# A change to a kernel

A Trainium2 kernel in raw Bass. Each change is traced through the code before it is run; then its result is given, and at the end why.

## The inputs

The reference program's inputs, by name, type and shape:

~~~text
x: float32 [8, 128, 128]
ctx_768: float32 [8, 128, 96]
L0_attn_W_in: float32 [128, 684]
L0_attn_W_out: float32 [256, 128]
L0_attn_dt_bias: float32 [4]
L0_attn_D_param: float32 [4]
L0_attn_Bn_g: float32 [64]
L0_attn_Bn_b: float32 [64]
L0_attn_Cn_g: float32 [64]
L0_attn_Cn_b: float32 [64]
L0_xattn_w_q: float32 [128, 1024]
L0_xattn_w_kv: float32 [96, 2048]
L0_xattn_w_out: float32 [1024, 128]
L0_xattn_b_out: float32 [128]
L0_ffn_w1: float32 [8, 512, 128]
L0_ffn_w2: float32 [8, 128, 256]
L0_ffn_router_w: float32 [8, 128]
L1_attn_W_qkv: float32 [384, 128]
L1_attn_b_qkv: float32 [384]
L1_attn_W_out: float32 [128, 128]
L1_attn_b_out: float32 [128]
L1_xattn_Wq: float32 [128, 1024]
L1_xattn_Wk: float32 [96, 1024]
L1_xattn_Wv: float32 [96, 1024]
L1_xattn_Wo: float32 [1024, 128]
L1_xattn_bo: float32 [128]
L1_xattn_q_down: float32 [128, 32]
L1_xattn_q_up: float32 [32, 1024]
L1_xattn_q_alpha: float32 [1]
L1_xattn_k_down: float32 [96, 32]
L1_xattn_k_up: float32 [32, 1024]
L1_xattn_k_alpha: float32 [1]
L1_xattn_v_down: float32 [96, 32]
L1_xattn_v_up: float32 [32, 1024]
L1_xattn_v_alpha: float32 [1]
L1_xattn_o_down: float32 [1024, 32]
L1_xattn_o_up: float32 [32, 128]
L1_xattn_o_alpha: float32 [1]
L1_xattn_Wk_ipa: float32 [96, 1024]
L1_xattn_Wv_ipa: float32 [96, 1024]
L1_ffn_w_router: float32 [128, 8]
L1_ffn_w_gating: float32 [128, 8]
L1_ffn_w_gate: float32 [8, 128, 512]
L1_ffn_w_up: float32 [8, 128, 512]
L1_ffn_w_down: float32 [8, 512, 128]
~~~

## The kernel

This version passes the check below. Parts that the changes do not touch are left out, as marked.

~~~python
from contextlib import ExitStack
import numpy as np
import concourse.bass as bass
from concourse import mybir
F32 = mybir.dt.float32
BF16 = mybir.dt.bfloat16
F32R = mybir.dt.float32r
ALU = mybir.AluOpType
ACT = mybir.ActivationFunctionType
AX = mybir.AxisListType.X
P = 128
NB = 8
# ... lines 13 to 37 left out
    def wait(self, n=None):
# ... lines 39 to 46 left out
class Program:
    def __init__(self, nc, ctx, early_ctx, cross0_ctx, a, out):
# ... lines 49 to 65 left out
        self.in_sem = {n: ctx.enter_context(nc.semaphore(f"{n}_in")) for n in (
            "w_in", "ssm_par", "w_out", "sel", "fold0", "cross0", "self", "cross1", "low_rank", "image")}
# ... lines 68 to 182 left out
    upper, strict, after = (sb(n, [P, P]) for n in ("upper", "strict", "after"))
# ... lines 184 to 213 left out
    def tensor_transposes(self, pe):
        self.pg.wait_loads(pe, "fold0")
        for t in range(NT):
            mm = self.pg.nc.tensor.transpose(self.g_ps[t // 4][:, (t % 4) * P:(t % 4) * P + DC], self.wv[:, t * P:(t + 1) * P],
                                             self.pg.ident[0:DC, 0:DC])
            if t % 4 == 3:
                mm.then_inc(self.wvt_ready, 1)
# ... lines 221 to 302 left out
class MixSteps:
    NI = NB * IPA
    def __init__(self, pg, ctx, start, last_banks):
# ... lines 306 to 312 left out
        uses = ["down", "q0", "q1", "k0", "k1", "v0", "v1", "o0", "o1", "wq_t0", "image", "K00", "wq_t1", "K01", "x", "Q00",
# ... lines 314 to 319 left out
        self.before = {u: uses[i - 2] for i, u in enumerate(uses) if i >= 2 and u not in self.own_bank}
# ... lines 321 to 349 left out
    def tensor_image(self, pe):
        self.free_bank(pe, "image")
        self.pg.wait_loads(pe, "image")
        for k in range(2):
            for t in range(NT):
                mm = self.pg.nc.tensor.matmul(self.bank("image")[:, (NT * k + t) * self.NI:(NT * k + t + 1) * self.NI],
# ... lines 356 to 444 left out
    def scalar_image(self, act):
        act.wait_ge(self.ready, self.made["image"])
        act.wait_ge(self.zeroed, 2)
        for k in range(2):
            for g in range(2):
                rows = slice(64 * g, 64 * g + 64)
                ins = self.pg.nc.scalar.copy(self.img2[k][rows, :, g, :], self.bank("image")[rows, NT * k * self.NI:NT * (k + 1) * self.NI].rearrange(
# ... lines 452 to 561 left out
def state_space_project(pg, fold0, zx, br, logd, past, now, upper, strict, after):
# ... lines 563 to 565 left out
    with ExitStack() as ctx:
        (var_ready, rstd_ready, xn_ready, xt_ready, xt_copied, zx_ready, small_ready, zx_copied,
         small_copied, bc_var_ready, bc_rstd_ready, masks0, masks_done, order_sem, sp_in, sp_exp, sp_one, sp_ln, sg_done,
         phase_in, phase_ready, trig_in, trig_done, adt_ready, dec_done, shift_in, shifted, silu_done, sel_done) = pg.sems("sp", (
            "var_ready rstd_ready xn_ready xt_ready xt_copied zx_ready small_ready zx_copied "
# ... lines 571 to 636 left out
        def _(pe):
# ... lines 638 to 643 left out
            for b in range(NB):
                pe.wait_ge(xt_copied, b // 4 + 1)
# ... lines 646 to 676 left out
        def _(act):
            for h in range(2):
                fold0.scalar_context(act, h)
            for h in range(2):
                act.wait_ge(xt_ready, 4 * h + 4)
                nc.scalar.copy(xt[:, 4 * h:4 * h + 4, :].rearrange("p b l -> p (b l)"),
                               pg.bank[h][:, :]).then_inc(xt_copied, 1)
# ... lines 684 to 798 left out
def state_space_mix(pg, start, zx, br, logd, past, now, upper, strict, after):
    nc = pg.nc
    w_out = pg.ssm["w_out"]
    with ExitStack() as ctx:
        steps = MixSteps(pg, ctx, start, (pg.bank[2], pg.bank[3], pg.bank[0]))
# ... lines 804 to 832 left out
        def _(pe):
# ... lines 834 to 852 left out
            def turn(j, p, ahead, nxt):
# ... lines 854 to 861 left out
                if ahead:
# ... lines 863 to 870 left out
                if ahead:
# ... lines 872 to 882 left out
        def _(act):
# ... lines 884 to 894 left out
            def turn(j, p, ahead, nxt):
                if ahead:
# ... lines 897 to 900 left out
                if ahead:
# ... lines 902 to 907 left out
        def _(dve):
# ... lines 909 to 925 left out
            def turn(j, p, ahead, nxt):
# ... lines 927 to 935 left out
                if ahead:
# ... lines 937 to 984 left out
def load_image_weights(pg, sp, ipa):
    for k, c in enumerate("vk"):
        pg.load(sp, "image", ipa[k], pg.a[f"L1_xattn_W{c}_ipa"])
def cross_attention(pg, layer, side, ffn, start):
# ... lines 989 to 992 left out
    with ExitStack() as ctx:
# ... lines 994 to 1026 left out
        NG, LAST = len(groups), NB - 1
# ... lines 1028 to 1058 left out
        before = {u: max([count[v] for v in uses[:i] if bank_of(v) == bank_of(u)], default=0) for i, u in enumerate(uses)}
# ... lines 1060 to 1138 left out
        def _(pe):
# ... lines 1140 to 1142 left out
            def x_transpose(n):
                if n < NB:
                    free_bank(("x", n, 0))
                    pe.wait_ge(xn_ready, n + 1 - DONE)
                    mm = nc.tensor.transpose(proj[0][:, 0:P], xn[n % 2][:, :], pg.ident[:, :])
                    if n < 5 or not layer:
                        mm.then_inc(proj_ready, 1)
                elif layer:
                    free_bank(("f", n - 5, 0))
                if n >= 5 and layer:
                    ffn.tensor_transpose(pe, n - 5, proj[0][:, P:2 * P], proj_ready)
# ... lines 1154 to 1177 left out
            def project_k(n, h):
                free_bank(("k", n, h))
                for t in range(4):
                    mm = nc.tensor.matmul(proj[h][:, t * P:(t + 1) * P], w["k"][:, (4 * h + t) * P:(4 * h + t + 1) * P],
                                          pg.ctx_t[:, n, :], start=True, stop=True)
                mm.then_inc(proj_ready, 1)
# ... lines 1184 to 1272 left out
            for j in range(LAST):
                n, ahead = j + 1, j + 2
                scores(n, 0)
                scores_t(j, 0)
                if j == 0:
                    x_transpose(2)
                if layer and j == 0:
                    image_transpose(0)
                if ahead < NB:
                    project_q(ahead, 0)
                    project_q(ahead, 1)
# ... lines 1284 to 1292 left out
                if ahead < NB:
                    if layer:
                        image_scores(ahead)
                    project_k(ahead, 0)
                    project_k(ahead, 1)
                x_transpose(j + 3)
# ... lines 1299 to 1313 left out
            if layer:
                x_transpose(LAST + 3)
# ... lines 1316 to 1327 left out
        def _(act):
# ... lines 1329 to 1335 left out
            def copy_xt(n):
                if n < NB:
                    act.wait_ge(proj_ready, count["x", n, 0])
                    ins = nc.scalar.copy(xt[n % 2][:, :], proj[0][:, 0:P])
                    if n < 5 or not layer:
                        ins.then_inc(proj_read, 1)
                if n >= 5 and layer:
                    ffn.scalar_copy(act, n - 5, proj[0][:, P:2 * P], proj_ready, count["f", n - 5, 0], proj_read)
# ... lines 1344 to 1366 left out
            for j in range(LAST):
                n, ahead = j + 1, j + 2
                exp(j, 0)
                if j == 0:
                    copy_xt(2)
                if layer and j == 0:
                    copy_p2(0)
                if ahead < NB:
                    copy_q(ahead, 0)
                exp(j, 1)
                if ahead < NB:
                    copy_q(ahead, 1)
# ... lines 1379 to 1385 left out
                if ahead < NB:
                    copy_k(ahead, 0)
                    copy_k(ahead, 1)
                copy_xt(j + 3)
                copy_max(n)
                if layer:
                    copy_vo(n, 2)
                    if ahead < NB:
                        image_exp(ahead)
# ... lines 1395 to 1404 left out
            if layer:
                copy_xt(LAST + 3)
# ... lines 1407 to 1410 left out
        def _(dve):
            V = nc.vector
            def norm_stats(n):
                V.bn_stats(st[:, n, :], pg.x[:, n, :]).then_inc(norm_order, 1)
            def norm_aggregate(n):
                dve.wait_ge(norm_order, 2 * (n - DONE) + 1)
                V.bn_aggr(mv[:, n, :], st[:, n, :]).then_inc(norm_order, 1)
                dve.wait_ge(norm_order, 2 * (n - DONE) + 2)
                V.tensor_scalar(ve[:, n:n + 1], mv[:, n, 1:2], EPS, None, ALU.add).then_inc(var_ready, 1)
            def norm_apply(n):
                dve.wait_ge(rstd_ready, n + 1 - DONE)
                if n >= 2 + DONE:
                    dve.wait_ge(proj_ready, count["x", n - 2, 0])
                V.tensor_scalar(xn[n % 2][:, :], pg.x[:, n, :], mv[:, n, 0:1], rs[:, n:n + 1], ALU.subtract,
                                ALU.mult).then_inc(xn_ready, 1)
# ... lines 1426 to 1473 left out
            norm_stats(2)
            norm_aggregate(2)
# ... lines 1476 to 1478 left out
            norm_apply(2)
# ... lines 1480 to 1507 left out
            for j in range(LAST):
                n, ahead = j + 1, j + 2
                if j + 3 < NB:
                    norm_stats(j + 3)
                    norm_aggregate(j + 3)
# ... lines 1513 to 1520 left out
                if j + 3 < NB:
                    norm_apply(j + 3)
                if layer and ahead < NB:
                    image_shift(ahead)
# ... lines 1525 to 1533 left out
                if layer and ahead < NB:
                    image_softmax(ahead)
# ... lines 1536 to 1576 left out
    def tensor_transposes(self, pe, half):
        pe.wait_ge(self.vw_copied, 1)
        if half:
            pe.wait_ge(self.vt_copied, 1)
        for b in range(4 * half, 4 * half + 4):
            mm = self.pg.nc.tensor.transpose(self.vt_ps[0:NH * IPA, (b % 4) * P:(b % 4 + 1) * P],
                                             self.vwb[:, b, :, :].rearrange("p h k -> p (h k)"), self.pg.ident[:, :])
        mm.then_inc(self.vt_ready, 1)
# ... lines 1585 to 1595 left out
class FoldSteps:
# ... lines 1597 to 1613 left out
        self.before = {(u, b): ([v for v, c in last[:i] if c == b] or [None])[-1] for i, (u, b) in enumerate(last)}
# ... lines 1615 to 1731 left out
    def vector_fold(self, dve, k):
        for n in (2 * k, 2 * k + 1):
            dve.wait_ge(self.g_high_done, n + 1)
            self.pg.nc.vector.tensor_tensor(self.start.g_low[:, heads_of(n), :], self.product_bank(n), self.start.g_high[:, heads_of(n), :],
                                            ALU.subtract).then_inc(self.g_low_done, 1)
# ... lines 1737 to 1762 left out
def self_attention(pg, start):
# ... lines 1764 to 1768 left out
    LAST = NB - 1
    with ExitStack() as ctx:
        (wt_ready, zeroed, wt_copied, bias_scaled, var_ready, rstd_ready, norm_order, xn_ready, xt_ready, xt_copied,
         q_ready, k_ready, v_ready, q_copied, k_copied, v_added, s_ready, s_read, nm_ready, nmt_ready, nmt_copied,
         st_ready, bias_added, exp_done, av_ready, av_copied, avt_ready, rinv_done, o_done, ot_ready, ot_copied,
         out_ready, bo_added, x_done) = pg.sems("sa", (
            "wt_ready zeroed wt_copied bias_scaled var_ready rstd_ready norm_order xn_ready xt_ready xt_copied "
# ... lines 1776 to 1795 left out
        image = ImageProducts(pg, ctx)
        steps = FoldSteps(pg, start, (pg.bank[3], pg.bank[2]), (*score, q_ps))
# ... lines 1798 to 1835 left out
        def _(pe):
            def x_transpose(n):
                pe.wait_ge(xn_ready, n + 1)
                if n:
                    pe.wait_ge(q_copied, min(n, 2) if n < 3 else n)
                if n >= 4:
                    pe.wait_ge(nmt_copied, n - 2)
                nc.tensor.transpose(xt_ps, xn[n % 2][:, :], pg.ident[:, :]).then_inc(xt_ready, 1)
            def project_q(n):
                pe.wait_ge(xt_copied, n + 1)
# ... lines 1846 to 1852 left out
            def project_k(n):
                pe.wait_ge(k_copied, n)
                if n >= 3:
                    pe.wait_ge(o_done, n - 2)
                for t in range(T):
                    mm = nc.tensor.matmul(k_ps[:, t * P:(t + 1) * P], wqk[:, 1, 4 * t:4 * t + 4, :].rearrange("p c w -> p (c w)"),
                                          xt[n % 2][:, :], start=True, stop=True)
                mm.then_inc(k_ready, 1)
            def project_v(n):
                pe.wait_ge(v_added, n)
                if n >= 4:
                    pe.wait_ge(x_done, n - 3)
                nc.tensor.matmul(v_ps, xt[n % 2][:, :], wvo[:, 0, :], start=True, stop=True).then_inc(v_ready, 1)
            def scores(n, c0):
                if c0 == 0:
                    pe.wait_ge(q_copied, n + 1)
                    pe.wait_ge(k_copied, n + 1)
                for k in range(2):
                    if NCH * n + c0 + k >= 2:
                        pe.wait_ge(s_read, NCH * n + c0 + k - 1)
                    nc.tensor.matmul(score[k][:, :], pg.ident_bf[:, :], alibi_bf[:, c0 + k, :, :].rearrange("p r k -> p (r k)"),
                                     start=True, stop=False)
                for t in range(T):
                    for k in range(2):
                        mm = nc.tensor.matmul(score[k][:, t * P:(t + 1) * P], strip_bf(qt[n % 3], t, c0 + k),
                                              strip_bf(kt[n % 3], t, c0 + k), start=False, stop=(t == T - 1))
                        if t == T - 1:
                            mm.then_inc(s_ready, 1)
            def max_transpose(n):
                pe.wait_ge(nm_ready, 2 * n + 2)
                pe.wait_ge(xt_copied, min(n + 3, NB))
                if n:
                    pe.wait_ge(nmt_copied, n)
                nc.tensor.transpose(nmt_ps, nm[n % 2][:, :, :, :].rearrange("p r k h -> p (r k h)"), pg.ident_bf[:, :]).then_inc(nmt_ready, 1)
            def scores_t(j, c0):
                if c0 == 0:
                    pe.wait_ge(nmt_copied, j + 1)
                    if j:
                        pe.wait_ge(exp_done, NCH * j)
                    else:
                        pe.wait_ge(steps.g_low_done, 4)
                else:
                    pe.wait_ge(exp_done, NCH * j + 2)
                nc.tensor.matmul(score_t[0][:, :], pg.ident_bf[:, :], alibi_bf[:, c0, :, :].rearrange("p r k -> p (r k)"),
                                 start=True, stop=False)
                for t in range(T):
                    for k in range(2):
                        nc.tensor.matmul(score_t[k][:, t * P:(t + 1) * P], strip(kt[j % 3], t, c0 + k),
                                         strip(qt[j % 3], t, c0 + k), start=(k == 1 and t == 0), stop=False)
                for t in range(T):
                    for k in range(2):
                        rows = slice(32 * (c0 + k), 32 * (c0 + k) + 32)
                        mm = nc.tensor.matmul(score_t[k][:, t * P:(t + 1) * P], sel4[rows, 4 * t + c0 + k, :],
                                              nmt[j % 2][rows, :], start=False, stop=(t == T - 1))
                        if t == T - 1:
                            mm.then_inc(st_ready, 1)
            def values(j, c):
                if c == 0:
                    pe.wait_ge(v_added, j + 1)
                    if j:
                        pe.wait_ge(av_copied, j)
                    else:
                        pe.wait_ge(image.vt_copied, 2)
                pe.wait_ge(exp_done, NCH * j + c + 1)
                for t in range(T):
                    mm = nc.tensor.matmul(av[VW * t:VW * (t + 1), c * P:(c + 1) * P], v[j % 3][:, 4 * t + c, :], pt[:, c, t, :],
                                          start=True, stop=True)
                if c == NCH - 1:
                    mm.then_inc(av_ready, 1)
            def values_transpose(j):
                pe.wait_ge(av_copied, j + 1)
                pe.wait_ge(k_copied, min(j + 3, NB))
                for c in range(NCH):
                    mm = nc.tensor.transpose(avt[:, c * P:(c + 1) * P], av_sb[:, c * P:(c + 1) * P], pg.ident[:, :])
                mm.then_inc(avt_ready, 1)
            def out_transpose(j):
                pe.wait_ge(o_done, j + 1)
                pe.wait_ge(v_added, min(j + 4, NB))
                nc.tensor.transpose(ot_ps, on[:, :], pg.ident[:, :]).then_inc(ot_ready, 1)
            def project_out(j):
                pe.wait_ge(ot_copied, j + 1)
                if j:
                    pe.wait_ge(x_done, j)
                nc.tensor.matmul(out_ps, ot[:, :], wvo[:, 1, :], start=True, stop=True).then_inc(out_ready, 1)
            pg.wait_loads(pe, "self")
            for k in range(4):
                nc.tensor.transpose(score_t[0][:, k * P:(k + 1) * P], w_nat[:, k, :], pg.ident[:, :]).then_inc(wt_ready, 1)
            steps.tensor_values_t(pe, 0, wt_copied)
            image.tensor_keys(pe)
            steps.tensor_values_t(pe, 1, wt_copied)
            steps.tensor_keys(pe, 0, 0)
# ... lines 1944 to 1953 stand in the diff
            x_transpose(1)
            image.tensor_transposes(pe, 1)
            scores(0, 0)
            project_q(1)
            project_k(1)
# ... lines 1959 to 1964 stand in the diff
                scores(n, 0)
                scores_t(j, 0)
                if j:
# ... lines 1968 to 1974 stand in the diff
                    out_transpose(j - 1)
                values(j, 1)
# ... lines 1977 to 1983 stand in the diff
                values(j, 2)
                max_transpose(n)
                values(j, 3)
            scores_t(LAST, 0)
            steps.tensor_x(pe, s_read, NCH * NB)
            values_transpose(LAST - 1)
            steps.tensor_keys(pe, 1, 0)
            scores_t(LAST, 2)
            for c in range(2):
                values(LAST, c)
            steps.tensor_queries(pe, 0, 0)
            out_transpose(LAST - 1)
            steps.tensor_queries(pe, 0, 1)
            steps.tensor_keys(pe, 1, 1)
            steps.tensor_maxima(pe, 0)
            for c in range(2, NCH):
                values(LAST, c)
            project_out(LAST - 1)
            steps.tensor_queries(pe, 1, 0)
            values_transpose(LAST)
            steps.tensor_maxima(pe, 2)
            steps.tensor_queries(pe, 1, 1)
            out_transpose(LAST)
            for q in range(2):
                steps.tensor_values(pe, q)
            project_out(LAST)
            for q in range(2, 4):
                steps.tensor_values(pe, q)
        @block.scalar
        def _(act):
            def copy_xt(n):
                act.wait_ge(xt_ready, n + 1)
                if n >= 2:
                    act.wait_ge(v_ready, n - 1)
                nc.scalar.copy(xt[n % 2][:, :], xt_ps).then_inc(xt_copied, 1)
            def copy_q(n):
                act.wait_ge(q_ready, n + 1)
                for t in range(T):
                    ins = nc.scalar.activation(qt[n % 3][:, t, :], q_ps[:, t * P:(t + 1) * P], ACT.Identity, bias=bqk[:, 0, t:t + 1])
                ins.then_inc(q_copied, 1)
            def copy_max(n):
                act.wait_ge(nmt_ready, n + 1)
                nc.scalar.copy(nmt[n % 2][:, :], nmt_ps).then_inc(nmt_copied, 1)
            def exp(j, c):
                if c % 2:
                    act.wait_ge(bias_added, 2 * j + c // 2 + 1)
                    src = pre[c // 2][:, :]
                else:
                    act.wait_ge(st_ready, NCH * j + c + 1)
                    src = score_t[0][:, :]
                nc.scalar.activation(pt[:, c, :, :].rearrange("p r l -> p (r l)"), src, ACT.Exp).then_inc(exp_done, 1)
            act.wait_ge(wt_ready, 4)
            act.wait_ge(zeroed, 1)
            heads = lambda k: score_t[0][:, k * P:(k + 1) * P].rearrange("p (h w) -> p h w", w=W)
            nc.scalar.mul(wqk[:, 0, :, 0:W], heads(0), SCALE).then_inc(wt_copied, 1)
            nc.scalar.copy(wqk[:, 1, :, 0:W], heads(1)).then_inc(wt_copied, 1)
            nc.scalar.copy(wvo[:, :, :].rearrange("p t d -> p (t d)"), score_t[0][:, 2 * P:4 * P]).then_inc(wt_copied, 1)
            steps.scalar_values_t(act)
            image.scalar_keys(act)
            for h in range(2):
# ... lines 2044 to 2051 stand in the diff
            copy_xt(1)
            image.scalar_transposes(act, 1)
            copy_q(1)
            copy_xt(2)
            copy_max(0)
            def copy_ot(j):
                act.wait_ge(ot_ready, j + 1)
                nc.scalar.copy(ot[:, :], ot_ps).then_inc(ot_copied, 1)
            def copy_av(j):
                act.wait_ge(av_ready, j + 1)
                nc.scalar.copy(av_sb[:, :], av[:, :]).then_inc(av_copied, 1)
            for j in range(LAST):
                exp(j, 0)
                exp(j, 1)
                if j + 2 < NB:
                    copy_q(j + 2)
                if j:
                    copy_ot(j - 1)
                exp(j, 2)
                if j + 3 < NB:
                    copy_xt(j + 3)
                exp(j, 3)
                copy_max(j + 1)
                copy_av(j)
            exp(LAST, 0)
            steps.scalar_x(act)
            for c in range(1, NCH):
                exp(LAST, c)
            steps.scalar_queries(act, 0, 0)
            copy_ot(LAST - 1)
            steps.scalar_queries(act, 0, 1)
            copy_av(LAST)
            for h in range(2):
                steps.scalar_queries(act, 1, h)
            copy_ot(LAST)
            steps.scalar_values(act, 1)
            steps.scalar_values(act, 3)
        @block.vector
        def _(dve):
            V = nc.vector
            def norm_stats(n):
                dve.wait_ge(pg.moe_gathered[n], 32)
                for k in range(2):
                    if k:
                        dve.wait_ge(combined, 2 * n + k)
                    V.scalar_tensor_tensor(pg.x[:, n, :], gathered[:, n, k, :], pg.moe_weight[:, n, k:k + 1], pg.x[:, n, :], ALU.mult,
                                           ALU.add).then_inc(combined, 1)
                dve.wait_ge(combined, 2 * n + 2)
                V.bn_stats(st[:, n, :], pg.x[:, n, :]).then_inc(norm_order, 1)
            def norm_aggregate(n):
                dve.wait_ge(norm_order, 2 * n + 1)
                V.bn_aggr(mv[:, n, :], st[:, n, :]).then_inc(norm_order, 1)
                dve.wait_ge(norm_order, 2 * n + 2)
                V.tensor_scalar(ve[:, n:n + 1], mv[:, n, 1:2], EPS, None, ALU.add).then_inc(var_ready, 1)
            def norm_apply(n):
                dve.wait_ge(rstd_ready, n + 1)
                if n >= 2:
                    dve.wait_ge(xt_ready, n - 1)
                V.tensor_scalar(xn[n % 2][:, :], pg.x[:, n, :], mv[:, n, 0:1], rs[:, n:n + 1], ALU.subtract,
                                ALU.mult).then_inc(xn_ready, 1)
            def copy_k(n):
                dve.wait_ge(k_ready, n + 1)
                V.tensor_tensor(kt[n % 3][:, :, :], k_ps[:, :].rearrange("p (t k) -> p t k", t=T),
                                bc(bqk[:, 1, :].unsqueeze(2), [P, T, P]), ALU.add).then_inc(k_copied, 1)
            def add_v(n):
                dve.wait_ge(v_ready, n + 1)
                V.tensor_tensor(v[n % 3][:, :, 0:W], v_ps.rearrange("p (h w) -> p h w", w=W),
                                bqkv[:, 2 * D:3 * D].rearrange("p (h w) -> p h w", w=W), ALU.add).then_inc(v_added, 1)
            def row_max(n, c):
                dve.wait_ge(s_ready, NCH * n + c + 1)
                V.tensor_reduce(m[n % 2][:, c::NCH], score[c % 2][:, :].rearrange("p (h k) -> p h k", k=P), AX, ALU.max,
                                negate=True).then_inc(s_read, 1)
            def split_max(n):
                dve.wait_ge(s_read, NCH * n + NCH)
                if n >= 2:
                    dve.wait_ge(nmt_ready, n - 1)
                four = bc(m[n % 2][:, :].unsqueeze(1), [P, NCH, NH])
                V.tensor_copy(nm[n % 2][:, :, 0, :], four).then_inc(nm_ready, 1)
                dve.wait_ge(nm_ready, 2 * n + 1)
                V.tensor_tensor(nm[n % 2][:, :, 1, :], four, nm[n % 2][:, :, 0, :], ALU.subtract).then_inc(nm_ready, 1)
            def add_bias(j, c):
                dve.wait_ge(st_ready, NCH * j + c + 1)
                V.tensor_tensor(pre[c // 2][:, :], score_t[1][:, :], alibi[:, c // 2, :, :].rearrange("p r k -> p (r k)"),
                                ALU.add).then_inc(bias_added, 1)
            def normalise(j):
                dve.wait_ge(avt_ready, j + 1)
                src = avt[:, :].rearrange("p (c t e) -> p t c e", c=NCH, t=T)
                V.reciprocal(rinv[:, :].rearrange("p (t c) -> p t c", t=T), src[:, :, :, W]).then_inc(rinv_done, 1)
                dve.wait_ge(rinv_done, j + 1)
                if j:
                    dve.wait_ge(ot_ready, j)
                V.tensor_tensor(on[:, :].rearrange("p (t c w) -> p t c w", t=T, c=NCH), src[:, :, :, 0:W],
                                bc(rinv[:, :].rearrange("p (t c) -> p t c", t=T).unsqueeze(3), [P, T, NCH, W]),
                                ALU.mult).then_inc(o_done, 1)
            def add_out(j):
                dve.wait_ge(out_ready, j + 1)
                dve.wait_ge(bo_added, j + 1)
                V.tensor_tensor(pg.x[:, j, :], out_ps, pg.x[:, j, :], ALU.add).then_inc(x_done, 1)
# ... lines 2150 to 2171 stand in the diff
            row_max(0, 3)
            split_max(0)
            for j in range(NB):
                n = j + 1
                if j + 3 < NB:
                    norm_stats(j + 3)
                    norm_aggregate(j + 3)
                if n < NB:
                    row_max(n, 0)
                    row_max(n, 1)
                add_bias(j, 1)
                if j:
                    normalise(j - 1)
                if j + 2 < NB:
                    add_v(j + 2)
                if j + 3 < NB:
                    norm_apply(j + 3)
                if n < NB:
                    row_max(n, 2)
                    row_max(n, 3)
                    split_max(n)
                if j == LAST:
                    steps.vector_keys(dve, 1, 0)
                add_bias(j, 3)
                if j == LAST:
                    steps.vector_keys(dve, 1, 1)
                    steps.vector_maxima(dve, 0)
                if j:
                    add_out(j - 1)
                if j + 2 < NB:
                    copy_k(j + 2)
                if j == LAST - 2:
                    steps.vector_stats(dve, x_done)
                if j == LAST - 1:
                    steps.vector_apply(dve)
            normalise(LAST)
            steps.vector_maxima(dve, 2)
            steps.vector_values(dve, 0)
            add_out(LAST)
            steps.vector_values(dve, 2)
class FeedForward:
    EARLY = NB - 2
    def __init__(self, pg, layer, ctx, side):
        self.pg, self.layer = pg, layer
        nc = pg.nc
        self.K = 2 if layer else 1
        self.FT = FT = 4 if layer else 2
        F = FT * P
        (self.router_in, self.norm_order, self.var_ready, self.rstd_ready, self.xn_ready, self.xt_ready, self.xt_copied,
         self.low_ready, self.router_t_ready, self.router_t_copied, self.lg_ready, self.lg_read, self.sub_done, self.e_done,
         self.ones_done, self.lower_done, self.order_sem) = pg.sems(f"rt{layer}", (
            "weights_in norm_order var_ready rstd_ready xn_ready xt_ready xt_copied low_ready weights_transposed weights_copied "
            "logits_ready logits_read shifted exp_done ones_done lower_done order"))
        (self.w_in_even, self.w_in_odd, self.wt_ready, self.down_copied, self.w_high, self.w_low, self.gu_ready, self.act_done,
         self.h_done, self.y_ready, self.x_done) = pg.sems(f"ex{layer}", (
            "even_weights_in odd_weights_in weights_transposed down_copied weights_high weights_low gate_up_ready "
            "act_done h_done y_ready x_done"))
        sb = lambda n, s, dt=F32: pg.sbuf(f"ff{layer}_{n}", s, dt, ctx=ctx, side=side)
        two = lambda n, s, dt=F32: [sb(f"{n}{p}", s, dt) for p in range(2)]
        self.st, self.mv, self.ve, self.rs = sb("st", [P, NB, 6]), sb("mv", [P, NB, 2]), sb("ve", [P, NB]), sb("rs", [P, NB])
        self.xn, self.xt = two("xn", [P, D]), sb("xt", [P, NB, P])
        self.xs = [sb(f"xt_{n}", [P, NB * P], F32R) for n in ("high", "low")]
        self.w_router, self.w_nat = sb("w_router", [P, self.K * NE]), sb("w_nat", [NE, D])
        self.down = two("down", [P, FT, D])
        if layer:
            self.gate_up = two("gate_up", [P, 2, F])
        else:
            self.w1, self.w2, self.w32 = two("w1", [P, 2 * FT, D]), two("w2", [P, F]), sb("w32", [P, 2, F])
        self.high, self.low = [sb("high0", [P, 2, F], F32R)], [sb("low0", [P, 2, F], F32R)]
    def sync_load(self, sp, e):
        a, p = self.pg.a, e % 2
        w_in = (self.w_in_even, self.w_in_odd)[p]
        if self.layer:
            sp.dma_start(self.gate_up[p][:, 0, :], a["L1_ffn_w_gate"][e]).then_inc(w_in, 16)
            sp.dma_start(self.gate_up[p][:, 1, :], a["L1_ffn_w_up"][e]).then_inc(w_in, 16)
            sp.dma_start(self.down[p][:, :, :], a["L1_ffn_w_down"][e].rearrange("(t p) d -> p t d", p=P)).then_inc(w_in, 16)
        else:
            sp.dma_start(self.w1[p][:, :, :], a["L0_ffn_w1"][e].rearrange("(t p) d -> p t d", p=P)).then_inc(w_in, 16)
            sp.dma_start(self.w2[p][:, :], a["L0_ffn_w2"][e]).then_inc(w_in, 16)
    def wait_weights(self, eng, e):
# ... lines 2252 to 2272 left out
    def vector_apply(self, dve, b):
        dve.wait_ge(self.rstd_ready, b + 1)
        if b >= 2:
            dve.wait_ge(self.xt_copied, b - 1)
# ... lines 2277 to 2281 left out
    def scalar_copy(self, act, b, src, ready, count, read):
        act.wait_ge(ready, count)
        self.pg.nc.scalar.copy(self.xt[:, b, :], src).then_inc(self.xt_copied, 1)
        self.pg.nc.scalar.copy(self.xs[0][:, b * P:(b + 1) * P], src).then_inc(read, 1)
    def gpsimd_low(self, pool, b, read, count):
        pool.wait_ge(self.xt_copied, b + 1)
# ... lines 2288 to 2371 left out
    def tensor(self, pe, last_sum):
# ... lines 2373 to 2378 left out
        down_copied, lg_read, lg_ready, late_copied, xt_copied, low_ready = (
            self.down_copied, self.lg_read, self.lg_ready, self.late_copied, self.xt_copied, self.low_ready)
# ... lines 2381 to 2580 left out
class SparseFeedForward:
# ... lines 2582 to 2585 left out
    def __init__(self, pg, ctx, side):
# ... lines 2587 to 2595 left out
        (self.xt_ready, self.xt_copied, self.w_copied, self.gate_ready, self.up_ready, self.silu_done, self.ht_done, self.y_ready,
         self.y_copied) = pg.sems("ex0", (
            "xt_ready xt_copied w_copied gate_ready up_ready silu_done ht_done y_ready y_copied"))
# ... lines 2599 to 2607 left out
        self.chosen, self.mask, self.before = sb("chosen", [P, NB, 2, NE]), sb("mask", [P, NB, NE], BF16), sb("before", [P, NB, NE], BF16)
# ... lines 2609 to 2780 left out
    def tensor(self, pe, exp_done):
# ... lines 2782 to 2808 left out
        def x_transpose(i):
            pe.wait_ge(self.tile_in[i % self.IN], 16 * (i // self.IN + 1))
            if i >= 2:
                pe.wait_ge(self.xt_copied, i - 1)
            nc.tensor.transpose(self.xt_ps[i % 2][:, 0:P], self.x_in[i % self.IN], pg.ident[:, :]).then_inc(self.xt_ready, 1)
        def hidden(i):
            pe.wait_ge(self.xt_copied, i + 1)
# ... lines 2816 to 2834 left out
        x_transpose(0)
        for i in range(self.TILES + 1):
            if i + 1 < self.TILES:
                x_transpose(i + 1)
# ... lines 2839 to 2842 left out
    def scalar(self, act):
# ... lines 2844 to 2865 left out
        def copy_x(i):
# ... lines 2867 to 2869 left out
            nc.scalar.copy(self.x_t[i % 2], self.xt_ps[i % 2][:, 0:P]).then_inc(self.xt_copied, 1)
# ... lines 2871 to 3313 left out
~~~

## The check

Each version is built for the chip and then run in the instruction-level simulator with its race detector on. The run must end, and the outputs must be finite and agree with the reference within bounds. A version can fail by a data race, a semaphore race, a deadlock, NaN or inf, wrong values, a read of memory that it has not written, or a refusal by the build. The simulator fills memory that was never written with NaN and refuses most reads of bytes that still belong to an earlier tile. The race detector takes semaphore waits and drains, with what follows from them, as order. Queue order serves between TensorE's matmuls and transposes, except in the row-tile case below; on another engine it does not order a compute instruction's write after an earlier compute instruction's read, whatever the distance. It also counts as data races, when nothing orders them, two engines on one PSUM bank and 32-partition quadrant, reads included; two matmuls from different row tiles of one tiling mode into one bank and quadrant; and two Pool instructions in which different Q7 cores both read or both write the same 16 partitions, the cores being counted from each operand's start partition. A wait on an engine's compute instruction covers its earlier compute instructions. Most reads of SBUF or PSUM bytes last written under another tensor's name are refused, padding included.

## Change 1, to the kernel above

~~~diff
--- before.py
+++ after.py
@@ -1944,10 +1944,10 @@
             steps.tensor_keys(pe, 0, 1)
             steps.tensor_fold(pe, 0)
             image.tensor_values(pe)
+            x_transpose(0)
             steps.tensor_fold(pe, 1)
+            image.tensor_transposes(pe, 0)
             pe.wait_ge(wt_copied, 3)
-            x_transpose(0)
-            image.tensor_transposes(pe, 0)
             project_q(0)
             project_k(0)
             project_v(0)
@@ -1959,6 +1959,8 @@
             project_v(1)
             scores(0, 2)
             x_transpose(2)
+            project_k(2)
+            project_v(2)
             max_transpose(0)
             for j in range(LAST):
                 n, ahead = j + 1, j + 2
@@ -1968,7 +1970,8 @@
                     values_transpose(j - 1)
                 if ahead < NB:
                     project_q(ahead)
-                    project_v(ahead)
+                    if j:
+                        project_v(ahead)
                 scores(n, 2)
                 values(j, 0)
                 if j:
@@ -1977,7 +1980,7 @@
                 scores_t(j, 2)
                 if j:
                     project_out(j - 1)
-                if ahead < NB:
+                if 0 < j < LAST - 1:
                     project_k(ahead)
                 if j + 3 < NB:
                     x_transpose(j + 3)
@@ -2044,8 +2047,8 @@
                 steps.scalar_keys(act, 0, h)
             steps.scalar_fold(act, 0)
             image.scalar_values(act)
+            copy_xt(0)
             steps.scalar_fold(act, 1)
-            copy_xt(0)
             image.scalar_transposes(act, 0)
             act.wait_ge(bias_scaled, 1)
             copy_q(0)
@@ -2150,22 +2153,22 @@
             pg.wait_loads(dve, "self")
             dve.wait_ge(pg.moe_weighted, 1)
             V.tensor_scalar(bqk[:, 0, :], bqk[:, 0, :], SCALE, None, ALU.mult).then_inc(bias_scaled, 1)
-            steps.vector_fold(dve, 0)
             norm_stats(0)
             norm_aggregate(0)
-            steps.vector_fold(dve, 1)
+            steps.vector_fold(dve, 0)
             norm_apply(0)
             norm_stats(1)
             norm_aggregate(1)
-            norm_stats(2)
-            norm_aggregate(2)
+            steps.vector_fold(dve, 1)
             norm_apply(1)
             dve.wait_ge(zeroed, 7)
             copy_k(0)
             add_v(0)
-            norm_apply(2)
+            norm_stats(2)
+            norm_aggregate(2)
             row_max(0, 0)
             row_max(0, 1)
+            norm_apply(2)
             copy_k(1)
             add_v(1)
             row_max(0, 2)
~~~

### Trace

1. Hunks in order.
- PE prologue: `x_transpose(0)` moves before `steps.tensor_fold(pe, 1)`, and `image.tensor_transposes(pe, 0)` moves before `pe.wait_ge(wt_copied, 3)`. This touches `xt_ps`, `vt_ps`, xn_ready, xt_ready and vt_ready.
- PE before the loop: `project_k(2)` and `project_v(2)` are added after `x_transpose(2)`. They touch xt[0], `k_ps`, `v_ps`, k_ready and v_ready.
- PE loop: `project_v(ahead)` runs only under `if j`.
- PE loop: `project_k(ahead)` runs only under `0 < j < LAST - 1`.
- ACT: `copy_xt(0)` moves before `scalar_fold(act, 1)`.
- DVE: norm steps for tiles 0 to 2 are interleaved differently with the folds and with `row_max(0, 0)` and `row_max(0, 1)`.

2. Trip counts. NB = 8 and LAST = 7. The old condition ahead < 8 gave j = 0..5, so k(2)..k(7). The new 0 < j < 6 gives j = 1..5, so k(3)..k(7), with k(2) issued in advance. For v, j = 1..5 gives v(3)..v(7), with v(2) in advance. Each tile appears once and in order, so the increment totals of k_ready and v_ready stay at 8.

3. Could the early products hang on `k_copied` or `v_added`? `project_k(2)` waits k_copied >= 2, met by DVE `copy_k(1)`. That follows `norm_apply(2)`, which needs xt_ready >= 1. `project_v(2)` waits v_added >= 2, met by `add_v(1)`. Neither DVE step needs anything PE issues after x_transpose(2). The waits `n >= 3` and `n >= 4` do not apply. No cycle arises here.

4. Does DVE reach `norm_apply(2)` before PE needs it? `row_max(0, 0)` and `row_max(0, 1)` need s_ready 1 and 2 from `scores(0, 0)`, which needs q_copied 1 and k_copied 1. `copy_k(0)` comes earlier on DVE. `scores(0, 2)` needs s_read 1 and 2, and then x_transpose(2) needs xn_ready 3. The order is acyclic.

5. What do the new products read? `project_k(2)` uses `xt[n % 2]`, which is xt[0], and so does `project_v(2)` (`nc.tensor.matmul(v_ps, xt[n % 2][:, :], ...)`). The bytes for tile 2 are written by ACT: `nc.scalar.copy(xt[n % 2][:, :], xt_ps).then_inc(xt_copied, 1)` in `copy_xt(2)`, raising xt_copied to 3. Which PE wait covers xt_copied >= 3?

6. Waits on xt_copied in PE order: `project_q(0)` needs 1 and `project_q(1)` needs 2. Then come project_k(1), project_v(1), scores(0, 2), x_transpose(2), project_k(2), project_v(2), and only then `max_transpose(0)` with `pe.wait_ge(xt_copied, min(n + 3, NB))`, that is 3. `project_k` and `project_v` have no xt_copied wait of their own. In the old order both came after max_transpose(0) and project_q(2); now they come before either.

7. Could another wait imply it? x_transpose(2) waits q_copied >= 2, but ACT issues `copy_q(1)` before `copy_xt(2)`, so that covers nothing of the copy. k_copied >= 2 and v_added >= 2 are DVE increments; copy_k(1) waits k_ready 2 and add_v(1) waits v_ready 2, both PE events on tile 1. DVE's norm_apply(2) waits on xt_ready, not xt_copied, and s_read 2 comes from the row maxima. None follows `copy_xt(2)`.

8. Could the reverse order hold, with the copy after the reads? copy_xt(2) waits xt_ready >= 3 and v_ready >= 1, both met before project_k(2). Thus the ACT write of xt[0] and the PE reads in k(2) and v(2) have no order in either direction. Indeed copy_xt(2) can start only once x_transpose(2) completes, while PE may issue project_k(2) directly, with k_copied possibly already 2. The products could read tile 0's activations.

9. Remaining places. copy_xt(4) overwrites xt[0] after xt_ready 5, and x_transpose(4) is issued after q(2), k(2) and v(2), so that write is closed. `values_transpose(0)` waits k_copied 3, met by copy_k(2) on DVE at j = 0. The early x_transpose(0) writes `xt_ps` near fold(1); the placement of `xt_ps` is in left-out lines and remains undecided.

10. Ranking: the missing order between copy_xt(2) and project_k(2) is absent on every schedule, and the race detector works on waits. A stale read would also give wrong values, but the race is met first. The forecast is a data race on xt[0] between ScalarE and TensorE.

Verdict before the run: it fails with a data race (chance of passing: 3 in 100).

### Result

The version failed with a data race.

~~~text
RaceCondition: Single-core race (core 0)
WRITE(sb_sa_xt0) without proper synchronization with prior op READ(sb_sa_xt0) which is PE instruction #1290, but this WRITE is only synchronized with PE instructions through #1285.
Prior Instruction I-5031 :  PE Matmult wait:S[sa_v_added]>=2 out=[dt.float32@bank7_set:[[512, 128], [1, 128]]] in=[dt.float32@sb_sa_wvo_set:[[256, 128], [1, 128]], dt.float32@sb_sa_xt0_set:[[128, 128], [1, 128]]] start_tensor_calc=True stop_tensor_calc=True tile_size=(128, 128) tile_position=(0, 0)  update:S[sa_v_ready]++1
Current Instruction I-6041 : ACT TensorCopy wait:S[sa_v_ready]>=1 out=[dt.float32@sb_sa_xt0_set:[[128, 128], [1, 128]]] in=[dt.float32@bank0_set:[[512, 128], [1, 128]]]  update:S[sa_xt_copied]++1
~~~

## Trying a fix

Steps 5 to 8 found it: WRITE is ScalarE's `copy_xt(2)` (I-6041), READ #1290 is `project_v(2)` (I-5031, `sa_v_added` >= 2). A repair must supply `xt_copied` >= 3 before `project_k(2)`; waiting there covers both products and keeps them ahead of `max_transpose(0)`.

~~~diff
--- before.py
+++ after.py
@@ -1960,4 +1960,5 @@
             scores(0, 2)
             x_transpose(2)
+            pe.wait_ge(xt_copied, 3)
             project_k(2)
             project_v(2)
~~~

The wait orders both products after `copy_xt(2)`, whose own needs, `xt_ready` 3 and `v_ready` 1, come from earlier PE instructions; `copy_q(1)` ahead of it needs only `project_q(1)`. No cycle or count changes. The risk is a hidden fault: `project_q(0)` no longer gets order after `vector_fold(1)` through `xn_ready`. The run passed that place without a report, so a left-out wait likely covers it. Chance of passing: 85 in 100.

The patched version passed the check.

The pass confirms that `xt_copied` >= 3 before `project_k(2)` closes the race without a deadlock; the patched version was not run on a chip. The patch cures the fault and adds no more order than both reads need. It gives up only the unsafe overlap with `copy_xt(2)`, and the products stay hoisted. The forecast's likely wait at `project_q(0)` is a guess at left-out lines. No printed line shows another place to mend.

## Why change 1 failed

The deciding rule, stated by the Trainium skill's architecture overview, is that engines run in parallel and synchronize only through semaphores. In the kernel before the change, `max_transpose(0)` and `project_q(2)`, each waiting for `xt_copied` 3, preceded both products, which inherited that order without a wait of their own. A chip could multiply tile 0's stale activations (not run).

The trace in hindsight. Steps 5 to 8 decided it. The message confirms the race for `project_v(2)`; it does not name `project_k(2)`, which has the same gap and comes earlier on PE. The doubt left in step 9, the early `x_transpose(0)` near `steps.tensor_fold(pe, 1)`, rested on left-out lines. The patched version keeps that move and the simulator accepts it; this settles nothing about a chip. The acyclic orders of steps 3 and 4 also fit that pass, although left-out lines there went unexamined.

To carry over. When a product is hoisted ahead of other instructions of its engine, list the waits it inherited from those predecessors. For each operand, check that a wait still covers the copy that fills its buffer for that tile.
